# A change to a kernel

A Trainium2 kernel in raw Bass. Each change is traced through the code before it is run; then its result is given, and at the end why.

## The inputs

The reference program's inputs, by name, type and shape:

~~~text
x: float32 [625, 1024]
src: int32 [10625]
dst: int32 [10625]
edge_type_8: int32 [10625]
edge_weight: float32 [10625]
L0_gnn_W: float32 [1024, 1024]
L0_mix_Wq: float32 [1024, 1024]
L0_mix_Wk: float32 [1024, 1024]
L0_mix_Wv: float32 [1024, 1024]
L0_mix_proj: float32 [1024, 256]
L0_ffn_router_w: float32 [1024, 16]
L0_ffn_router_b: float32 [16]
L0_ffn_w_gate: float32 [16, 1024, 1408]
L0_ffn_w_up: float32 [16, 1024, 1408]
L0_ffn_w_down: float32 [16, 1408, 1024]
L0_ffn_sw_gate: float32 [1024, 1408]
L0_ffn_sw_up: float32 [1024, 1408]
L0_ffn_sw_down: float32 [1408, 1024]
L1_gnn_weight: float32 [8, 1024, 1024]
L1_gnn_root: float32 [1024, 1024]
L1_gnn_bias: float32 [1024]
L1_gnn_w_gate: float32 [2048, 1024]
L1_gnn_b_gate: float32 [1024]
L1_mix_Wqkv: float32 [1024, 3072]
L1_mix_bqkv: float32 [3072]
L1_mix_Wout: float32 [1024, 1024]
L1_mix_bout: float32 [1024]
L1_mix_omega: float32 [64, 256]
L1_ffn_w_router: float32 [1024, 8]
L1_ffn_w1: float32 [8, 1024, 64]
L1_ffn_w3: float32 [8, 1024, 64]
L1_ffn_w2: float32 [8, 64, 1024]
L1_ffn_ws1: float32 [1024, 64]
L1_ffn_ws3: float32 [1024, 64]
L1_ffn_ws2: float32 [64, 1024]
~~~

## The kernel

This version passes the check below. Parts that the changes do not touch are left out, as marked.

~~~python
import concourse.bass as bass
from concourse import mybir
ALU = mybir.AluOpType
ACT = mybir.ActivationFunctionType
F32 = mybir.dt.float32
F32R = mybir.dt.float32r
BF16 = mybir.dt.bfloat16
I32 = mybir.dt.int32
U32 = mybir.dt.uint32
U16 = mybir.dt.uint16
AX = mybir.AxisListType.X
N, D, T, TP = 625, 1024, 5, 125
NT, H = 628, 314
KD = D // 128
EC = 85
NCH, NBK = 123, 40
# ... lines 17 to 24 left out
        self.name, self.sem, self.step, self.n, self.at = name, nc.alloc_semaphore(name), step, 0, {}
    def up(self, *keys):
        self.n += self.step
        for k in keys:
            self.at[k] = self.n
        return self.sem, self.step
class Quiet:
# ... lines 32 to 36 left out
    def snap(self, *a, **k):
        return 0
# ... lines 39 to 41 left out
    def wait_ge(self, sig, *key):
        v = sig.n if not key else sig.at.get(key[0], 0) if self.counting else sig.at[key[0]]
        if v > self.had.get(sig.name, 0):
            self.e.wait_ge(sig.sem, v)
            self.had[sig.name] = v
class Banks:
    def __init__(self, nc):
        self.ps = nc.alloc_psum_tensor("ps", [128, 8, 512], F32)
        self.emptied = [Sig(nc, f"bank{b}_emptied") for b in range(8)]
        self.begin()
    def begin(self):
        self.next, self.held, self.group, self.need, self.outs = 0, set(), {}, {}, {}
# ... lines 54 to 56 left out
        for key, got in self.group.items():
# ... lines 58 to 62 left out
    def take(self, key, n=1, wide=1):
        got, at = [], self.next
        for i in range(8):
            b = (self.next + i) % 8
            if len(got) == n:
                break
            if b in self.held or (wide == 2 and (b % 2 or b + 1 in self.held)):
                continue
            got.append(b)
            at = (b + wide) % 8
        assert len(got) == n, key
        self.next = at
        self.need[key] = [[self.last[b + j] for j in range(wide) if self.last[b + j]] for b in got]
        for i, b in enumerate(got):
            for j in range(wide):
                self.last[b + j] = (self.emptied[b], ("all", key, i))
        self.group[key] = got
        return got
    def before(self, key, i=None):
        return self.need[key][i] if i is not None else [x for y in self.need[key] for x in y]
    def out(self, key, i=0, tag=None):
        self.outs.setdefault((key, i), []).append(tag)
        return self.emptied[self.group[key][i]].sem, 1
    def done(self, key, i=0, tag=None):
        return self.emptied[self.group[key][i]], (key, i, tag)
    def empty(self, key, i=0):
        return self.emptied[self.group[key][i]], ("all", key, i)
    def one(self, b, rows=128, a=0, n=512):
        return self.ps[0:rows, b, a:a + n]
    def two(self, b, rows=slice(0, 128)):
        return self.ps[rows, b:b + 2, 0:H]
    def halves(self, b, rows=128):
        return [self.one(b, rows, 0, H), self.one(b + 1, rows, 0, H)]
class Chunk:
    def __init__(self, key, src, n, region, keep=None, pool=False):
        self.key, self.src, self.n, self.region, self.keep, self.pool = key, src, n, region, keep, pool
class Weights:
    def __init__(self, m):
        self.m, self.all, self.of = m, [], {}
    def add(self, key, src, n, region, **how):
        self.of[key] = len(self.all)
        self.all.append(Chunk(key, src, n, region, **how))
    def place(self, raws, rings):
        for r in range(3):
            mine = [c for c in self.all if c.region == r]
            was, held, slot = {}, {}, 0
# ... lines 109 to 129 left out
        self.nc, self.base, self.size = nc, (nc.sbuf_base + 31) // 32 * 32, size
        nc.alloc_sbuf_tensor("slab", [128, size // 4], F32)
    def at(self, name, off, n, dt=F32):
        assert off % 32 == 0 and off + n * (2 if dt in (BF16, U16) else 4) <= self.size, (name, off, n)
        return self.nc.alloc_sbuf_tensor_at(name, [128, n], dt, offset=self.base + off)[:, :]
def mm(e, out, l, r, start, stop):
    return e.matmul(out, l, r, start=start, stop=stop, skip_group_check=True)
# ... lines 137 to 142 left out
def tt(e, out, x, y, op):
    return e.tensor_tensor(out, x, y, op)
def ts(e, out, x, s1, s2, op0, op1=None):
    return e.tensor_scalar(out, x, s1, s2, op0) if op1 is None else e.tensor_scalar(out, x, s1, s2, op0, op1)
def stt(e, out, x, s, y, op0, op1):
    return e.scalar_tensor_tensor(out=out, in0=x, scalar=s, in1=y, op0=op0, op1=op1)
def lo_of(e, lo, src, hi):
    return e.tensor_tensor(lo, src, hi.bitcast(F32), ALU.subtract)
def rows(ap, k):
    return ap.rearrange("p (t d) -> p t d", t=k)
def two(ap):
    return ap.rearrange("p (i n) -> p i n", i=2)
def W2(a, lo, hi, half):
    return a[lo * 128:hi * 128, half * 512:(half + 1) * 512].rearrange("(k p) c -> p k c", p=128)
class Program:
    def __init__(self, nc, a, out):
        self.nc, self.a, self.out = nc, a, out
        self.memory(nc)
        m = self.m
# ... lines 162 to 168 stand in the diff
        self.sigs = {}
        self.units = []
        for f0 in range(0, FB, 2):
            fbs = list(range(f0, min(f0 + 2, FB)))
# ... lines 173 to 175 left out
        self.x = m["x"][0:TP, :]
# ... lines 177 to 183 stand in the diff
        self.oR1 = o; o += 2 * 5120 * 4
        self.oR2 = o; o += 2 * 5024 * 4 + 64
        self.oR3 = o; o += 40352
        self.oX = o; o += 5120 * 4
# ... lines 188 to 191 left out
        def at(name, off, n, dt=F32):
            m[name] = M.at(name, off, n, dt)
# ... lines 194 to 196 left out
        R1, R2, R3, U, W = self.oR1, self.oR2, self.oR3, self.oU, self.oW
# ... lines 198 to 222 left out
        for i in range(2):
            at(f"od{i}", U + 12576 + i * 2528, NT, F32R)
            for j, n in enumerate(("lc", "lh", "ll")):
                at(f"{n}{i}", (U + 17632 if i == 0 else R3 + 12544) + j * 512, 128, F32R)
        at("soh", R2, NBK * EC, BF16)
        at("ssc", R2 + 6816, NBK * EC, BF16)
# ... lines 229 to 244 stand in the diff
        at("xin", R1, 1024)
        pair("xe0", R3, KD * C0)
        pair("xe1", R3 + 6272, KD * C0)
        pair("heT", R3 + 12544, FB * C0)
# ... lines 249 to 290 left out
        def small(name, n, dt=F32):
            at(name, o[0], n, dt)
            o[0] += (n * (2 if dt == BF16 else 4) + 31) // 32 * 32
# ... lines 294 to 299 left out
        small("zrow", 128)
        small("ones", 128, F32R)
# ... lines 302 to 317 stand in the diff
        small("dat", EC * 4)
        small("bkr", NCH + 1)
        at("ei", R2 + 27776, 3 * EC, I32)
        for n in ("kvf0", "kvf1"):
            at(n, S1, 256)
            S1 += 1024
# ... lines 324 to 330 stand in the diff
        small("r1", T)
        small("r2", T)
        small("nrm", T)
# ... lines 334 to 346 left out
    def s(self, name):
        if name not in self.sigs:
            self.sigs[name] = Sig(self.nc, name)
        return self.sigs[name]
    def landed(self, name):
        name = "landed_" + name
        if name not in self.sigs:
            self.sigs[name] = Sig(self.nc, name, 16)
        return self.sigs[name]
    def weights(self):
        a, m = self.a, self.m
        W = self.W = Weights(m)
# ... lines 359 to 495 left out
    def gpsimd(self, e):
        q = Line(e, self.counting)
# ... lines 498 to 508 stand in the diff
        e.dma_start(m["w"][0:TP, :], a["edge_weight"].rearrange("(p c) -> p c", p=TP)).then_inc(*self.landed("edge_weight").up(0))
        e.dma_start(m["bcol"], a["bcol"]).then_inc(*self.landed("bcol").up(0))
        e.dma_start(m["tri"], a["tri"]).then_inc(*self.landed("tri").up(0))
# ... lines 512 to 517 stand in the diff
                q.wait_ge(self.s("x_plus_xn"), T - 1)
                q.wait_ge(self.landed("placed"), 2 * T - 1)
            elif c.region:
                key = self.last0 if c.region == 1 else self.last1
                q.wait_ge(self.s("product"), key)
                q.wait_ge(*self.low(key))
            dst = c.at.rearrange("p (k c) -> p k c", k=c.src.shape[1]) if len(c.src.shape) == 3 else c.at
            e.dma_start(dst, c.src).then_inc(*self.landed(c.raw).up(c.key))
# ... lines 526 to 534 left out
    def a_high(self, q, key):
        for c in self.W.due(key, self.split):
            q.wait_ge(self.landed(c.raw), c.key)
            self.a_place(q, c)
            q.e.activation(c.hi, c.at, ACT.Copy).then_inc(*self.s("high").up(c.key))
            self.split += 1
# ... lines 541 to 550 left out
    def v_low(self, q, key):
        for c in self.W.due(key, self.split):
            if not c.pool:
                q.wait_ge(self.s("high"), c.key)
                lo_of(q.e, c.lo, c.at, c.hi).then_inc(*self.s("low").up(c.key))
            self.split += 1
# ... lines 557 to 566 left out
    def t_pair(self, q, key):
        b, = self.ps.take(key, 1, 2)
# ... lines 569 to 584 stand in the diff
            for j in range(min(2, nk - 2 * i)):
                k = 2 * i + j
                if ready:
                    q.wait_ge(*ready(k))
                for t in range(T):
                    if k == 0:
                        for emptied in self.ps.before(group, t):
                            q.wait_ge(*emptied)
                    c = slice(j * 512, (j + 1) * 512)
# ... lines 594 to 608 stand in the diff
        self.xd = self.ps.done(group, T - 1)
    def v_stats(self, q, L, t, c):
        o = self.m["st"][0:TP, t * 12 + c * 6:t * 12 + c * 6 + 6]
        i = self.m["x"][0:TP, t * D + c * 512:t * D + (c + 1) * 512]
        q.e.bn_stats(o, i).then_inc(*self.s("stats").up((L, t, c)))
        self.stats_at = (L, t, c)
    def t_features(self, q):
        e, m, ps = q.e, self.m, self.ps
        for n in ("Wk", "Wq"):
            bs = ps.take(n, 4)
# ... lines 619 to 621 left out
            for o in range(KD):
# ... lines 623 to 630 left out
                for k in range(KD):
                    R = [(m["proj_h"][:, k * 256:(k + 1) * 256], m["proj_l"][:, k * 256:(k + 1) * 256])]
# ... lines 633 to 636 left out
        e, m, ps = q.e, self.m, self.ps
        tot = m["ssc"][0:TP, EC - 1:NBK * EC:EC]
        b, = ps.take("counts", 1)
        for emptied in ps.before("counts"):
# ... lines 641 to 662 left out
        e, m, S = q.e, self.m, self.s("sorted")
# ... lines 664 to 764 left out
        self.xd = self.s("stats"), self.stats_at
    def p_sort(self, q):
# ... lines 767 to 781 left out
        for c in range(EC):
            to = bass.IndirectOffsetOnAxis(ap=m["idx"][0:TP, c:c + 1].bitcast(U32), axis=0)
# ... lines 784 to 797 left out
        e, ps = q.e, self.ps
        buf, _ = self.layernorm_of(L)
# ... lines 800 to 809 left out
        e, m, ps = q.e, self.m, self.ps
# ... lines 811 to 825 left out
        e, m, ps = q.e, self.m, self.ps
        buf, keep = self.layernorm_of(L)
        S = self.s("deviation")
# ... lines 829 to 881 left out
        m, ps = self.m, self.ps
# ... lines 883 to 894 left out
        e, m, ps = q.e, self.m, self.ps
        S = self.s("mix0_sums")
# ... lines 897 to 924 left out
        bs = ps.take("kv", 4)
        for emptied in ps.before("kv"):
# ... lines 927 to 936 left out
        for emptied in ps.before("zs"):
# ... lines 938 to 957 left out
        e, m, ps = q.e, self.m, self.ps
        for (group, h, _, x0, x1, hi, _) in self.elu_pieces():
# ... lines 960 to 978 left out
        keys = [(*p[0], p[1]) for p in self.elu_pieces()]
# ... lines 980 to 982 left out
        e, m, ps = q.e, self.m, self.ps
        for (group, h, src, x0, x1, hi, lo) in self.elu_pieces():
# ... lines 985 to 1021 left out
        self.xd = ps.done(("num", 1), T - 1)
    def t_adjacency(self, q):
        e, m, ps = q.e, self.m, self.ps
# ... lines 1025 to 1037 left out
        e, m, ps = q.e, self.m, self.ps
# ... lines 1039 to 1050 left out
        e, m, ps, regs = q.e, self.m, self.ps, self.regs
# ... lines 1052 to 1135 left out
        e, m, ps = q.e, self.m, self.ps
# ... lines 1137 to 1180 left out
        e, m, ps, S = q.e, self.m, self.ps, self.s("routed")
# ... lines 1182 to 1191 left out
            ins = ts(e, lt, src, m["bcol"][:, 32:33], None, ALU.add) if R == 0 else e.tensor_copy(lt, src)
# ... lines 1193 to 1234 left out
        e, m, S = q.e, self.m, self.s("routed")
# ... lines 1236 to 1247 left out
        e, m, ps, S = q.e, self.m, self.ps, self.s("routed")
# ... lines 1249 to 1300 left out
        e, m, ps = q.e, self.m, self.ps
# ... lines 1302 to 1318 left out
        e, m, ps = q.e, self.m, self.ps
# ... lines 1320 to 1342 left out
        e, m, ps = q.e, self.m, self.ps
# ... lines 1344 to 1372 left out
        ps, xin = self.ps, self.m["xin"]
        bs = ps.take(("enter", x), 2)
        for emptied in ps.before(("enter", x)):
# ... lines 1376 to 1381 left out
        ps = self.ps
        bs = ps.take((n, x), 3)
        for emptied in ps.before((n, x)):
# ... lines 1385 to 1394 left out
        ps = self.ps
        bs = ps.take(("turn", x), 3)
        for emptied in ps.before(("turn", x)):
# ... lines 1398 to 1403 left out
    def t_down(self, q, x):
        ps = self.ps
        bs = ps.take(("down", x), 2)
        for emptied in ps.before(("down", x)):
# ... lines 1408 to 1410 left out
        for f in range(FB):
            hi, lo = self.t_chunk(q, ("wd", x, f))
            L = tuple(self.m["heT_" + j][:, f * C0:(f + 1) * C0] for j in "hl")
# ... lines 1414 to 1417 left out
        e, m, ps = q.e, self.m, self.ps
# ... lines 1419 to 1463 left out
    def a_entered(self, q, x, j):
        hi, _, src = self.entered(x, j)
# ... lines 1466 to 1471 left out
    def v_entered(self, q, x, j):
        hi, lo, src = self.entered(x, j)
# ... lines 1474 to 1479 left out
    def a_turned(self, q, x, j):
        hi, _, src = self.turned(x, j)
# ... lines 1482 to 1485 left out
    def v_turned(self, q, x, j):
        hi, lo, src = self.turned(x, j)
# ... lines 1488 to 1500 left out
        e, m, ps = q.e, self.m, self.ps
# ... lines 1502 to 1545 left out
        m, ps = self.m, self.ps
# ... lines 1547 to 1562 left out
    def p_experts(self, q):
# ... lines 1564 to 1566 left out
        for i in range(2 * T):
            q.wait_ge(self.s("normalized"), (1, i // 2))
            to = bass.IndirectOffsetOnAxis(ap=m["sdi"][0:TP, i:i + 1].bitcast(U32), axis=0)
# ... lines 1570 to 1577 left out
        q.wait_ge(self.s("product"), ("wd", E0 - 1, FB - 1))
# ... lines 1579 to 1581 left out
        for i in range(2 * T):
            if i > 6:
                q.wait_ge(self.s("combined"), i - 7)
            of = bass.IndirectOffsetOnAxis(ap=m["sgi"][0:TP, i:i + 1].bitcast(U32), axis=0)
# ... lines 1586 to 1632 stand in the diff
        q.wait_ge(S)
        tt(e, slot, slot, same[:, 1:NCH + 1], ALU.mult).then_inc(*S.up())
# ... lines 1635 to 1665 stand in the diff
        q.wait_ge(*self.T_ready(2))
        self.t_trn(q, ("qkv", 8))
        self.t_trn(q, ("qkv", 0))
# ... lines 1669 to 1682 stand in the diff
            q.wait_ge(*ps.done(("qkv", 16 + p)))
            vf = m["oT"][:, 7 * NT:8 * NT]
# ... lines 1685 to 1709 stand in the diff
        bs = ps.take(key, 3)
        for emptied in ps.before(key):
# ... lines 1712 to 1717 left out
    def t_queries(self, q, p, s):
        m, ps = self.m, self.ps
        key = ("q", p, s)
        bs = ps.take(key, 2, 2)
        for emptied in ps.before(key):
            q.wait_ge(*emptied)
        q.wait_ge(self.s("z_low"), ("zq", p))
        for c2 in range(2):
            R = [tuple(m["zq_" + j][:, s * NT + i * H:s * NT + (i + 1) * H] for j in "hl") for i in range(2)]
            ins = mm3(q.e, ps.halves(bs[c2]), self.om(s, c2 * 128, (c2 + 1) * 128), R, True, True)
        ins.then_inc(*self.s("attention_sums").up(key))
    def t_values(self, q, p, s):
        m, ps = self.m, self.ps
        key = ("kv", p, s)
        b, = ps.take(key, 1)
        for emptied in ps.before(key):
# ... lines 1734 to 1737 left out
        for t in range(T):
            L = tuple(m["va_" + j][0:TP, t * 256 + s * 128:t * 256 + (s + 1) * 128] for j in "hl")
            R = [tuple(m[f"kp{s}_{j}"][0:TP, t * 256:(t + 1) * 256] for j in "hl")]
# ... lines 1741 to 1743 left out
        ps = self.ps
        key = ("kw", p, s)
        b, = ps.take(key, 1)
        for emptied in ps.before(key):
# ... lines 1748 to 1752 left out
    def t_attend(self, q, p, s):
        m, ps = self.m, self.ps
        key = ("out", p, s)
        outs = self.t_pair(q, key)
        q.wait_ge(*ps.done(("kw", p, s), 0, "low"))
        q.wait_ge(self.s("feature_low"), ("q", p, s))
        for c2 in range(2):
            L = tuple(m[f"kw{s}_{j}"][:, c2 * 128:(c2 + 1) * 128] for j in "hl")
            R = [tuple(m[f"qp{s}_{j}"][:, c2 * NT + i * H:c2 * NT + (i + 1) * H] for j in "hl") for i in range(2)]
# ... lines 1762 to 1764 left out
        ps = self.ps
# ... lines 1766 to 1773 left out
    def a_feature(self, q, kind, p, s):
        e, m, ps = q.e, self.m, self.ps
        dst, cut, et = self.feature_of(kind, p, s)
# ... lines 1777 to 1782 left out
        for i, (c, src) in enumerate(self.pieces(kind, p, s)):
            shape = two if kind == "q" else (lambda z: z)
            e.activation(shape(cut(et, c)), src, ACT.Exp).then_inc(*self.s("feature").up((kind, p, s, i)))
            e.activation(shape(cut(m[dst + "_h"], c)), src, ACT.Exp).then_inc(*ps.out((kind, p, s), i))
    def v_feature(self, q, kind, p, s):
        m, ps = self.m, self.ps
        dst, cut, et = self.feature_of(kind, p, s)
# ... lines 1790 to 1794 left out
    def a_z(self, q, nm, p):
        e, m, ps = q.e, self.m, self.ps
        col = (8 if nm == "zk" else 0) + p
        bias = m["bcol"][:, col:col + 1]
        zf = m["et0" if nm == "zk" else "et1"][:, 0:2 * NT].rearrange("p (s i n) -> p s i n", s=2, i=2)
        A, B = slice(0, 64), slice(64, 128)
# ... lines 1801 to 1812 left out
        e, m, ps = q.e, self.m, self.ps
# ... lines 1814 to 1822 left out
    def a_attention(self, q):
        e, m, ps = q.e, self.m, self.ps
# ... lines 1825 to 1833 left out
        self.a_high(q, ("qkv", 8))
        self.a_z(q, "zk", 0)
        self.a_high(q, ("qkv", 0))
        self.a_z(q, "zq", 0)
# ... lines 1838 to 1847 stand in the diff
            if p:
                q.wait_ge(self.s("turned_values"), p - 1)
# ... lines 1850 to 1858 stand in the diff
                if p:
                    q.wait_ge(self.s("attention_sums"), ("kv", p - 1, 1))
# ... lines 1861 to 1895 stand in the diff
        return hi, lo, self.ps.one(self.ps.group["v", p][i], TP, 0, (tb - ta) * 128).rearrange("p (t z c) -> p t z c", t=tb - ta, z=2)
    def a_part(self, q, k):
        q.wait_ge(self.s("attended"), 6 if k < 4 else 7)
        q.wait_ge(self.s("attention_sums"), ("q", 7, 1) if k < 4 else ("out", 7, 1))
        q.e.activation(self.m[f"oh{k}"], self.m["oT"][:, k * NT:(k + 1) * NT], ACT.Copy).then_inc(*self.s("out_high").up(k))
    def v_part(self, q, k):
        q.wait_ge(self.s("out_high"), k)
        lo_of(q.e, self.m[f"ol{k}"], self.m["oT"][:, k * NT:(k + 1) * NT], self.m[f"oh{k}"]).then_inc(*self.s("out_low").up(k))
# ... lines 1904 to 1929 left out
        m, ps = self.m, self.ps
# ... lines 1931 to 1938 left out
    def v_attention(self, q):
        e, m, ps = q.e, self.m, self.ps
# ... lines 1941 to 1943 left out
        self.v_low(q, ("qkv", 8))
        self.v_z(q, "zk", 0)
        self.v_low(q, ("qkv", 0))
        self.v_z(q, "zq", 0)
# ... lines 1948 to 1995 stand in the diff
# ... lines 1996 to 1999 left out
    def t_rel(self, q, r, o):
        key = ("rel", r, o)
        outs = self.t_pair(q, key)
# ... lines 2003 to 2011 left out
    def t_count_in(self, q, r):
        m = self.m
        outs = self.t_pair(q, ("in", r))
# ... lines 2015 to 2020 left out
    def t_sums(self, q, r):
        e, m = q.e, self.m
        q.wait_ge(self.landed("norm_by_nodes"), 1)
        for k in range(KD):
            outs = self.t_pair(q, (("agg", r), k))
# ... lines 2026 to 2033 left out
    def a_relations(self, q):
        e, m, ps = q.e, self.m, self.ps
        ua = m["ua"]
        for i, (n, b) in enumerate((("nh", "nat_h"), ("nl", "nat_l"))):
            q.wait_ge(self.s("attention_sums"), ("out", 7, 1))
# ... lines 2039 to 2048 stand in the diff
# ... lines 2049 to 2055 left out
            for o in range(KD):
                self.a_high(q, ("rel", r, o))
# ... lines 2058 to 2063 stand in the diff
        if r:
            q.wait_ge(*ps.done((("agg", r - 1), KD - 1)))
        else:
            q.wait_ge(self.s("product"), ("Wout", 1, 3))
        ts(q.e, two(m["icnt"]), ps.two(ps.group["in", r][0]), 2.0, None, ALU.max).then_inc(*ps.out(("in", r)))
        q.wait_ge(*ps.done(("in", r)))
        q.e.reciprocal(m["icnt"], m["icnt"]).then_inc(*self.s("over_count").up(r))
    def v_mean(self, q, r, k):
        m, ps = self.m, self.ps
        q.wait_ge(self.s("aggregated"), (("agg", r), k))
        q.wait_ge(self.s("over_count"), r)
        if r or k > 1:
            was = (r, k - 2) if k > 1 else (r - 1, KD - 2 + k)
# ... lines 2077 to 2083 stand in the diff
        c = slice(k * NT, (k + 1) * NT)
        q.wait_ge(self.s("mean_high"), (r, k))
        lo_of(q.e, m["T_l"][:, c], m[f"ta{k % 2}"], m["T_h"][:, c]).then_inc(*self.s("mean_low").up((r, k)))
# ... lines 2087 to 2103 stand in the diff
                if k < KD:
# ... lines 2105 to 2107 left out
            for o in range(KD):
# ... lines 2109 to 2111 left out
                q.wait_ge(self.s("product"), key)
                q.wait_ge(*ps.done(("rel", r - 1, o) if r else ("root", o)))
                tt(e, uo, ps.two(ps.group[key][0]), uo, ALU.add).then_inc(*ps.out(key))
                if r == 7:
                    c = slice(o * NT, (o + 1) * NT)
                    q.wait_ge(self.s("u_high"), o)
                    lo_of(e, m["uT_l"][:, c], ua[:, c], m["uT_h"][:, c]).then_inc(*self.s("u_low").up(o))
# ... lines 2119 to 2124 stand in the diff
            if r:
                q.wait_ge(self.s("counts"), r - 1)
            steps = rows(m["steps"][0:TP, :], T)
            e.dma_start(steps, self.d_adj[r * N:(r + 1) * N, :].rearrange("(s p) n -> p s n", p=TP)).then_inc(*self.landed("steps").up(r))
# ... lines 2129 to 2131 left out
            e.tensor_tensor(rows(self.counts(r)[0:TP, :], T)[:, :, 0:NT - 1], steps[:, :, 1:NT], steps[:, :, 0:NT - 1], ALU.subtract).then_inc(*self.s("counts").up(r))
    def t_gate(self, q):
        e, m, ps = q.e, self.m, self.ps
        for o in range(KD):
            outs = self.t_pair(q, ("z", o))
# ... lines 2137 to 2150 left out
    def t_back(self, q, o):
        ps = self.ps
        bs = ps.take(("back", o), 2)
        for emptied in ps.before(("back", o)):
# ... lines 2155 to 2160 left out
        e, m, ps = q.e, self.m, self.ps
# ... lines 2162 to 2173 left out
    def v_gate(self, q):
        e, m, ps = q.e, self.m, self.ps
        t0, t1, t2 = (m[n] for n in ("t0", "t1", "t2"))
        G = self.s("gate")
        for o in range(KD):
# ... lines 2179 to 2184 left out
            else:
                q.wait_ge(self.s("product"), ("rel", 7, KD - 1))
            tt(e, t2, m["TG_h"][:, c].bitcast(F32), m["TG_l"][:, c].bitcast(F32), ALU.add).then_inc(*G.up())
            q.wait_ge(G)
            q.wait_ge(self.s("tanh"), o)
            tt(e, t1, t1, t2, ALU.subtract).then_inc(*G.up())
            q.wait_ge(G)
            q.wait_ge(*ps.done(("z", o)))
            tt(e, t1, t1, t0, ALU.mult).then_inc(*G.up())
# ... lines 2194 to 2200 stand in the diff
    def v_back(self, q, o):
        ps = self.ps
        bs = ps.group["back", o]
        xv = rows(self.x, T)[:, :, o * 128:(o + 1) * 128]
        q.wait_ge(self.s("back"), o)
        q.wait_ge(*self.xd)
        tt(q.e, xv[:, 0:4, :], ps.one(bs[0], TP).rearrange("p (t c) -> p t c", t=4), xv[:, 0:4, :], ALU.add).then_inc(*ps.out(("back", o), 0))
        tt(q.e, xv[:, 4, :], ps.one(bs[1], TP, 0, 128), xv[:, 4, :], ALU.add).then_inc(*ps.out(("back", o), 1))
        self.xd = ps.done(("back", o), 1)
# ... lines 2210 to 2230 left out
    def t_weigh(self, q, j):
        m = self.m
        outs = self.t_pair(q, ("cwj", j))
# ... lines 2234 to 2241 left out
        e, m, ps = q.e, self.m, self.ps
# ... lines 2243 to 2266 left out
        e, m, ps = q.e, self.m, self.ps
# ... lines 2268 to 2299 left out
        e, m, S = q.e, self.m, self.s("routed")
# ... lines 2301 to 2310 left out
def _arrays(i):
# ... lines 2312 to 2322 left out
    sel = np.zeros((128, NF1 * 128), np.float32)
    for c in range(9 * 64):
        sel[c // 64, c] = 1.0
# ... lines 2326 to 2337 stand in the diff
    w3 = np.concatenate([f["L1_ffn_w3"].transpose(1, 0, 2).reshape(D, 512), f["L1_ffn_ws3"]], axis=1)
# ... lines 2339 to 2345 stand in the diff
        "swd": f["L0_ffn_sw_down"], "wg": f["L0_ffn_w_gate"], "wu": f["L0_ffn_w_up"], "wd": f["L0_ffn_w_down"],
        "rel": np.stack([cb(w) for w in f["L1_gnn_weight"]]), "root": cb(f["L1_gnn_root"]),
        "gate": cb(f["L1_gnn_w_gate"]).reshape(8, 128, 2, 1024).transpose(0, 2, 1, 3),
# ... lines 2349 to 2367 left out
~~~

## The check

Each version is built for the chip and then run in the instruction-level simulator with its race detector on. The run must end, and the outputs must be finite and agree with the reference within bounds. A version can fail by a data race, a semaphore race, a deadlock, NaN or inf, wrong values, a read of memory that it has not written, or a refusal by the build. The simulator fills memory that was never written with NaN and refuses most reads of bytes that still belong to an earlier tile.

## Change 1, to the kernel above

~~~diff
--- before.py
+++ after.py
@@ -162,7 +162,6 @@
         self.d = {n: nc.dram_tensor("scr_" + n, (128, 5120), F32).ap() for n in ("nh", "nl", "th", "tl")}
         self.d_edges = nc.dram_tensor("scr_edges", (128 * NCH, 4), F32).ap()
         self.d_adj = nc.dram_tensor("scr_adj", ((NBK + 1 + NCH) * TP, NT), F32).ap()
-        self.d_x = nc.dram_tensor("scr_x", (TP, T * D), F32).ap()
         self.ei = nc.dram_tensor("scr_ei", (E0 * C0 + 2 * N, D), F32).ap()
         self.eo = nc.dram_tensor("scr_eo", (E0 * C0, D), F32).ap()
         self.ps = Banks(nc)
@@ -177,7 +176,7 @@
         self.ident, self.iota = m["cst"][:, 0:128], m["cst"][:, 128:128 + NT]
         self.weights()
         self.regs = [nc.alloc_register(mybir.EngineType.DVE, f"adj{i}") for i in range(8)]
-        self.slots = [nc.alloc_register(mybir.EngineType.Pool, f"slot{i}") for i in range(8)]
+        self.slots = [nc.alloc_register(mybir.EngineType.SP, f"slot{i}") for i in range(4)]
     def memory(self, nc):
         M = Memory(nc, SLAB)
         o = 0
@@ -229,16 +228,12 @@
         at("smk", R2 + 13632, NBK * EC, BF16)
         at("st1", R2 + 13632, NBK * EC)
         at("dg", R2 + 13632, NCH + 1, F32R)
-        X = self.oX
         for i in range(4):
-            at(f"bod{i}", X + i * 1280, NT, BF16)
-            at(f"blc{i}", X + 5120 + i * 256, 128, BF16)
-            at(f"acc{i}", X + 6144 + i * 2528, NT)
-        at("seb", X + 16256, NCH * 4)
-        at("bias", X + 18240, NCH)
-        at("same", X + 18752, NCH + 1)
-        at("bslot", X + 19264, NCH)
-        at("brows", X + 19776, NCH, I32)
+            at(f"acc{i}", R3 + 20224 + i * 2528, NT)
+        for i in range(6):
+            at(f"bod{i}", R3 + 30336 + i * 1280, NT, BF16)
+        for i in range(8):
+            at(f"blc{i}", R3 + 38016 + i * 256, 128, BF16)
         at("steps", R3, T * NT)
         at("icnt", R3 + 12576, NT)
         at("xn", R1, 5120)
@@ -302,16 +297,19 @@
         small("trib", 128, BF16)
         small("oneb", 128, BF16)
         spair("om", 512)
-        self.brow_at = o[0]
-        small("brow", 1280)
-        B = self.brow_at
+        B = o[0]
+        small("et1", 1280)
+        at("seb", B, NCH * 4)
+        at("bias", B + 1984, NCH)
+        at("same", B + 2496, NCH + 1)
+        at("bslot", B + 3008, NCH)
+        at("brows", B + 3520, NCH, I32)
         at("ta0", B, NT)
         at("ta1", B + 2528, NT)
         at("se", B, NCH * 4)
         pair("sw", B + 1984, NCH)
         at("off", B + 3008, 2 * NCH, I32)
         at("idx", B + 4000, EC, I32)
-        at("et1", B, 1280)
         S1 = o[0]
         for n in ("srcf", "dstf", "typf", "w", "bk", "blk"):
             small(n, EC)
@@ -324,7 +322,7 @@
         at("kw1_h", S0, 256, F32R)
         at("kw1_l", S1, 256, F32R)
         assert S1 + 1024 <= o[0]
-        small("bcol", 6 * 8)
+        small("bcol", 7 * 8)
         small("st", T * 12)
         small("mv", T * 2)
         small("r0", T)
@@ -498,11 +496,12 @@
         self.p_sort(q)
         self.p_adjacency(q)
         self.p_experts(q)
-        self.p_attention(q)
+        self.p_tallies(q)
         self.p_relations(q)
     def sync(self, e):
         q = Line(e, self.counting)
         a, m = self.a, self.m
+        blocks = list(self.blocks())
         for i, n in enumerate(("src", "dst", "edge_type_8")):
             e.dma_start(m["ei"][0:TP, i * EC:(i + 1) * EC], a[n].rearrange("(p c) -> p c", p=TP)).then_inc(*self.landed(n).up(0))
         e.dma_start(m["cst"], a["cst"]).then_inc(*self.landed("cst").up(0))
@@ -512,6 +511,11 @@
         for c in self.W.all:
             if c.key == ("Wq", 0):
                 e.dma_start(rows(self.x, T), a["x"].rearrange("(t p) d -> p t d", p=TP)).then_inc(*self.landed("x").up(0))
+            n = self.W.of[c.key] - self.W.of["Wout", 0, 0] - 4
+            if 0 <= n < 16:
+                self.s_store_tallies(q, [*blocks[n - 1][2][3:], *blocks[n][2][:3]] if n else blocks[n][2][:3])
+            elif n == 16:
+                self.s_store_tallies(q, blocks[15][2][3:])
             if c.raw_over:
                 q.wait_ge(*self.low(c.raw_over.key))
             elif c.region == 1 and c.raw in ("er0", "er1"):
@@ -569,16 +573,21 @@
         for emptied in self.ps.before(key):
             q.wait_ge(*emptied)
         return self.ps.halves(b)
-    def t_trn(self, q, key, name="T"):
+    def t_trn(self, q, key, name="T", slot=None):
         outs = self.t_pair(q, key)
         hi, lo = self.t_chunk(q, key)
         for k in range(KD):
             c = slice(k * 128, (k + 1) * 128)
             ins = mm3(q.e, outs, (hi[:, c], lo[:, c]), self.Tk(k, name), k == 0, k == KD - 1)
-        ins.then_inc(*self.s("product").up(key))
-    def t_nat(self, q, name, h, nk, lhs, ready=None, more=()):
+            if k == KD - 1:
+                ins.then_inc(*self.s("product").up(key))
+            if slot is not None:
+                self.t_tally(q, slot + k)
+    def t_nat(self, q, name, h, nk, lhs, ready=None, more=(), slot=None):
         group = (name, *more, h)
         bs = self.ps.take(group, T)
+        if slot is not None:
+            self.ps.held = set(bs)
         for i in range((nk + 1) // 2):
             key = (name, *more, h, i)
             hi, lo = self.t_chunk(q, key)
@@ -594,15 +603,19 @@
                     ins = mm3(q.e, [self.ps.one(bs[t], TP)], lhs(k, t), [(hi[:, c], lo[:, c])], k == 0, k == nk - 1)
                     if k == nk - 1:
                         ins.then_inc(*self.s("product").up((*group, "t", t), key))
-            if k < nk - 1:
-                ins.then_inc(*self.s("product").up(key))
+                    elif t == T - 1 and j == min(2, nk - 2 * i) - 1:
+                        ins.then_inc(*self.s("product").up(key))
+                    if slot is not None:
+                        self.t_tally(q, slot + k * T + t)
+        self.ps.held = set()
+    def v_add_x1(self, q, group, h, t):
+        c = slice(t * D + h * 512, t * D + (h + 1) * 512)
+        q.wait_ge(self.s("product"), (*group, "t", t))
+        q.wait_ge(*self.xd)
+        tt(q.e, self.x[:, c], self.ps.one(self.ps.group[group][t], TP), self.x[:, c], ALU.add).then_inc(*self.ps.out(group, t))
     def v_add_x(self, q, group, h, stats=None):
-        e = q.e
         for t in range(T):
-            c = slice(t * D + h * 512, t * D + (h + 1) * 512)
-            q.wait_ge(self.s("product"), (*group, "t", t))
-            q.wait_ge(*self.xd)
-            tt(e, self.x[:, c], self.ps.one(self.ps.group[group][t], TP), self.x[:, c], ALU.add).then_inc(*self.ps.out(group, t))
+            self.v_add_x1(q, group, h, t)
             if stats is not None:
                 q.wait_ge(*self.ps.done(group, t))
                 self.v_stats(q, stats, t, h)
@@ -1586,47 +1599,63 @@
             e.indirect_dma_start(m[f"yg{i % 7}"][0:TP, :], None, self.eo[:, :], of).then_inc(*self.landed(f"gathered{i % 7}").up(i))
     def om(self, s, a, b):
         return tuple(self.m["om_" + j][:, s * 256 + a:s * 256 + b] for j in "hl")
-    def tally(self, p, i):
-        n = 2 * (9 * p + i - 4)
-        return range(max(n, 0), min(n + 2, NCH))
-    def t_tally(self, q, p, i):
+    def blocks(self):
+        keys = [("Wout", h, i) for h in range(2) for i in range(4)] + [("root", o) for o in range(KD)]
+        n = 0
+        for b, key in enumerate(keys):
+            size = 10 if b < 8 else 8
+            yield b, key, [c for c in range(n - 21, n + size - 21) if 0 <= c < NCH]
+            n += size
+    def tally_halves(self, c):
+        ps = self.ps
+        if c + 21 < 80:
+            return [(i, slice(i * H, (i + 1) * H), ps.one(ps.group["tally", c][i], TP, 0, H)) for i in range(2)]
+        return [(0, slice(0, NT), ps.two(ps.group["tally", c][0], slice(0, TP)))]
+    def t_tally(self, q, slot):
+        m, ps = self.m, self.ps
+        c = slot - 21
+        if not 0 <= c < NCH:
+            return
+        if slot < 80:
+            bs = ps.take(("tally", c), 2)
+        else:
+            b, = ps.take(("tally", c), 1, 2)
+            bs = [b, b + 1]
+        for emptied in ps.before(("tally", c)):
+            q.wait_ge(*emptied)
+        q.wait_ge(self.s("chunk_sources"), c)
+        q.wait_ge(self.s("chunk_signs"), c)
+        for h in range(2):
+            ins = mm(q.e, ps.one(bs[h], TP, 0, H), m[f"blc{c % 8}"][:, 0:TP], m[f"bod{c % 6}"][:, h * H:(h + 1) * H], True, True)
+        ins.then_inc(*self.s("tallied").up(c))
+    def a_signs(self, q, chunks):
         m = self.m
-        for c in self.tally(p, i):
-            outs = self.t_pair(q, ("tally", c))
-            q.wait_ge(self.s("chunk_sources"), c)
-            q.wait_ge(self.s("chunk_signs"), c)
-            for h in range(2):
-                ins = mm(q.e, outs[h][0:TP], m[f"blc{c % 4}"][:, 0:TP], m[f"bod{c % 4}"][:, h * H:(h + 1) * H], True, True)
-            ins.then_inc(*self.s("tallied").up(c))
-    def a_tally(self, q, p, i):
-        m = self.m
-        for c in self.tally(p, i + 1):
+        for c in chunks:
             q.wait_ge(self.s("chunk_bias"), 0)
-            if c > 3:
-                q.wait_ge(self.s("tallied"), c - 4)
-            q.e.activation(m[f"bod{c % 4}"], self.iota, ACT.Sign, bias=m["bias"][:, c:c + 1]).then_inc(*self.s("chunk_signs").up(c))
-    def v_tally(self, q, p, i):
+            if c > 5:
+                q.wait_ge(self.s("tallied"), c - 6)
+            q.e.activation(m[f"bod{c % 6}"], self.iota, ACT.Sign, bias=m["bias"][:, c:c + 1]).then_inc(*self.s("chunk_signs").up(c))
+    def v_tally(self, q, c):
         m, ps = self.m, self.ps
-        if (p, i) == (0, 2):
-            self.v_slots(q)
-        for c in self.tally(p, i):
-            acc, was = m[f"acc{c % 4}"][0:TP, :], m[f"acc{(c - 1) % 4}"][0:TP, :]
-            q.wait_ge(self.s("tallied"), c)
-            if c > 3:
-                q.wait_ge(self.landed(f"tally{c % 4}"), c - 4)
-            src = ps.two(ps.group["tally", c][0], slice(0, TP))
+        acc, was = m[f"acc{c % 4}"][0:TP, :], m[f"acc{(c - 1) % 4}"][0:TP, :]
+        q.wait_ge(self.s("tallied"), c)
+        if c > 3:
+            q.wait_ge(self.landed(f"tally{c % 4}"), c - 4)
+        for i, cut, src in self.tally_halves(c):
+            shape = two if len(src.shape) == 3 else (lambda z: z)
             if c:
-                q.wait_ge(*ps.done(("tally", c - 1)))
-                ins = stt(q.e, two(acc), two(was), m["same"][0:TP, c:c + 1], src, ALU.mult, ALU.add)
+                for j, _, _ in self.tally_halves(c - 1):
+                    q.wait_ge(*ps.done(("tally", c - 1), j))
+                ins = stt(q.e, shape(acc[:, cut]), shape(was[:, cut]), m["same"][0:TP, c:c + 1], src, ALU.mult, ALU.add)
             else:
-                q.wait_ge(self.landed("x_kept"), 0)
-                ins = q.e.tensor_copy(two(acc), src)
-            ins.then_inc(*ps.out(("tally", c)))
+                q.wait_ge(self.s("attended"), 7)
+                ins = q.e.tensor_copy(acc[:, cut], src)
+            ins.then_inc(*ps.out(("tally", c), i))
     def v_slots(self, q):
         e, m, S = q.e, self.m, self.s("slots")
         bkr, nxt = m["bkr"][0:TP, 0:NCH], m["bkr"][0:TP, 1:NCH + 1]
         same, slot = m["same"][0:TP, :], m["bslot"][0:TP, :]
-        q.wait_ge(self.landed("x_kept"), 0)
+        q.wait_ge(self.s("feature_low"), ("q", 7, 1))
         e.memset(same[:, 0:1], 0.0).then_inc(*S.up())
         tt(e, same[:, 1:NCH + 1], bkr, nxt, ALU.is_equal).then_inc(*S.up())
         stt(e, slot, self.iota[0:TP, 0:NCH], float(NBK + 1), bkr, ALU.add, ALU.subtract).then_inc(*S.up())
@@ -1635,31 +1664,30 @@
         q.wait_ge(S)
         tt(e, slot, slot, bkr, ALU.add).then_inc(*S.up())
         q.wait_ge(S)
-        ts(e, m["brows"][0:TP, :], slot, float(TP), m["bcol"][0:TP, 33:34], ALU.mult, ALU.add).then_inc(*S.up("rows"))
+        ts(e, m["brows"][0:TP, :], slot, float(TP), None, ALU.mult).then_inc(*S.up("rows"))
         q.wait_ge(self.landed("chunks_again"), 0)
         ts(e, m["bias"], m["seb"].rearrange("p (c f) -> p c f", f=4)[:, :, 1], -1.0, -0.5, ALU.mult, ALU.add).then_inc(*self.s("chunk_bias").up(0))
-    def p_attention(self, q):
+    def p_tallies(self, q):
         e, m = q.e, self.m
         seb = m["seb"].rearrange("p (c f) -> p c f", f=4)
-        q.wait_ge(self.s("normalized"), (2, T - 1))
-        e.dma_start(self.d_x, self.x).then_inc(*self.landed("x_kept").up(0))
-        q.wait_ge(self.landed("x_kept"), 0)
+        q.wait_ge(self.s("feature_low"), ("q", 7, 1))
         e.dma_start(m["seb"], self.d_edges.rearrange("(p c) f -> p (c f)", p=128)).then_inc(*self.landed("chunks_again").up(0))
         q.wait_ge(self.landed("chunks_again"), 0)
-        for c in range(NCH + 2):
-            if c < NCH:
-                if c > 3:
-                    q.wait_ge(self.s("tallied"), c - 4)
-                e.tensor_scalar(m[f"blc{c % 4}"], self.iota[:, 0:128], seb[:, c, 0:1], None, ALU.is_equal).then_inc(*self.s("chunk_sources").up(c))
-            if c > 1:
-                c -= 2
-                q.wait_ge(*self.ps.done(("tally", c)))
-                q.wait_ge(self.s("slots"), "rows")
-                to = bass.IndirectOffsetOnAxis(ap=m["brows"][0:TP, c:c + 1].bitcast(U32), axis=0)
-                e.indirect_dma_start(self.d_adj, to, m[f"acc{c % 4}"][0:TP, :], None).then_inc(*self.landed(f"tally{c % 4}").up(c))
-        for i in range(4):
-            q.wait_ge(self.landed(f"tally{i}"), NCH - 1 - (NCH - 1 - i) % 4)
-        e.dma_start(self.x, self.d_x).then_inc(*self.landed("x_back").up(0))
+        for c in range(NCH):
+            if c > 7:
+                q.wait_ge(self.s("tallied"), c - 8)
+            else:
+                q.wait_ge(self.s("attended"), 7)
+            e.tensor_scalar(m[f"blc{c % 8}"], self.iota[:, 0:128], seb[:, c, 0:1], None, ALU.is_equal).then_inc(*self.s("chunk_sources").up(c))
+    def s_store_tallies(self, q, chunks):
+        e, m = q.e, self.m
+        for c in chunks:
+            q.wait_ge(self.s("slots"), "rows")
+            e.reg_load(self.slots[c % 4], m["brows"][0:1, c:c + 1])
+            v = e.snap(self.slots[c % 4], min_val=0, max_val=(NBK + NCH) * TP)
+            for i, _, _ in self.tally_halves(c):
+                q.wait_ge(*self.ps.done(("tally", c), i))
+            e.dma_start(self.d_adj[bass.ds(v, TP), :], m[f"acc{c % 4}"][0:TP, :]).then_inc(*self.landed(f"tally{c % 4}").up(c))
     def t_attention(self, q):
         e, m, ps = q.e, self.m, self.ps
         q.wait_ge(*self.low(("om", 0)))
@@ -1669,14 +1697,10 @@
         for p in range(8):
             self.t_keys(q, p, 0)
             self.t_queries(q, p, 0)
-            self.t_tally(q, p, 0)
             if p:
                 self.t_attend(q, p - 1, 1)
-            self.t_tally(q, p, 1)
             self.t_trn(q, ("qkv", 16 + p))
-            self.t_tally(q, p, 2)
             self.t_keys(q, p, 1)
-            self.t_tally(q, p, 3)
             bs = ps.take(("v", p), 2)
             for emptied in ps.before(("v", p)):
                 q.wait_ge(*emptied)
@@ -1685,25 +1709,20 @@
             for t in range(T):
                 ins = e.transpose(ps.one(bs[t // 4], TP, (t % 4) * 128, 128), vf[:, t * TP:(t + 1) * TP], self.ident)
             ins.then_inc(*self.s("turned_values").up(p))
-            self.t_tally(q, p, 4)
             if p < 7:
                 self.t_trn(q, ("qkv", 9 + p))
-            self.t_tally(q, p, 5)
             self.t_queries(q, p, 1)
-            self.t_tally(q, p, 6)
             self.t_values(q, p, 0)
             if p < 7:
                 self.t_trn(q, ("qkv", 1 + p))
-            self.t_tally(q, p, 7)
             self.t_turn_values(q, p, 0)
             self.t_values(q, p, 1)
-            self.t_tally(q, p, 8)
             self.t_attend(q, p, 0)
             self.t_turn_values(q, p, 1)
         self.t_attend(q, 7, 1)
         oh = lambda k, t: tuple(m[f"o{j}{k}"][:, t * TP:(t + 1) * TP] for j in "hl")
-        self.t_nat(q, "Wout", 0, KD, oh, lambda k: (self.s("out_low"), k))
-        self.t_nat(q, "Wout", 1, KD, oh)
+        self.t_nat(q, "Wout", 0, KD, oh, lambda k: (self.s("out_low"), k), slot=0)
+        self.t_nat(q, "Wout", 1, KD, oh, slot=40)
     def t_keys(self, q, p, s):
         m, ps = self.m, self.ps
         key = ("k", p, s)
@@ -1838,10 +1857,8 @@
         for p in range(8):
             self.a_feature(q, "k", p, 0)
             self.a_feature(q, "q", p, 0)
-            self.a_tally(q, p, 0)
             if p:
                 self.a_out(q, p - 1, 1)
-            self.a_tally(q, p, 1)
             self.a_high(q, ("qkv", 16 + p))
             vf = m["oT"][:, 7 * NT:8 * NT]
             q.wait_ge(self.s("product"), ("qkv", 16 + p))
@@ -1850,9 +1867,7 @@
             else:
                 q.wait_ge(self.landed("kept_norm"), 3)
             e.activation(two(vf), ps.two(ps.group["qkv", 16 + p][0]), ACT.Identity, bias=m["bcol"][:, 40 + p:41 + p]).then_inc(*ps.out(("qkv", 16 + p)))
-            self.a_tally(q, p, 2)
             self.a_feature(q, "k", p, 1)
-            self.a_tally(q, p, 3)
             for i in range(2):
                 hi, _, src = self.va(p, i)
                 q.wait_ge(self.s("turned_values"), p)
@@ -1861,35 +1876,25 @@
                 else:
                     q.wait_ge(self.s("halves_of_va"), 1)
                 e.activation(hi, src, ACT.Copy).then_inc(*ps.out(("v", p), i, "high"))
-            self.a_tally(q, p, 4)
             if p < 7:
                 self.a_high(q, ("qkv", 9 + p))
                 self.a_z(q, "zk", p + 1)
-            self.a_tally(q, p, 5)
             self.a_feature(q, "q", p, 1)
-            self.a_tally(q, p, 6)
             if p == 7:
                 for k in range(4):
                     self.a_part(q, k)
             self.a_kvf(q, p, 0)
             if p < 7:
                 self.a_high(q, ("qkv", 1 + p))
-            self.a_tally(q, p, 7)
             self.a_kw(q, p, 0)
             if p < 7:
                 self.a_z(q, "zq", p + 1)
             self.a_kvf(q, p, 1)
-            self.a_tally(q, p, 8)
             self.a_out(q, p, 0)
             self.a_kw(q, p, 1)
         self.a_out(q, 7, 1)
         for k in range(4, 8):
             self.a_part(q, k)
-        q.wait_ge(self.s("feature_low"), ("q", 7, 1))
-        e.dma_start(m["brow"][0:TP, 0:D], self.a["bout"].partition_broadcast(TP)).then_inc(*self.landed("brow").up(0))
-        for h in range(2):
-            for i in range(4):
-                self.a_high(q, ("Wout", h, i))
     def va(self, p, i):
         ta, tb = ((0, 4), (4, 5))[i]
         hi, lo = (self.m["va_" + j][0:TP, :].rearrange("p (t z c) -> p t z c", t=T, z=4)[:, ta:tb, 0:4:3, :] for j in "hl")
@@ -1948,48 +1953,35 @@
         for p in range(8):
             self.v_feature(q, "k", p, 0)
             self.v_feature(q, "q", p, 0)
-            self.v_tally(q, p, 0)
             if p:
                 self.v_tail(q, p - 1)
-            self.v_tally(q, p, 1)
             self.v_low(q, ("qkv", 16 + p))
-            self.v_tally(q, p, 2)
             self.v_feature(q, "k", p, 1)
-            self.v_tally(q, p, 3)
             for i in range(2):
                 hi, lo, src = self.va(p, i)
                 q.wait_ge(*ps.done(("v", p), i, "high"))
                 lo_of(e, lo, src, hi).then_inc(*ps.out(("v", p), i, "low"))
-            self.v_tally(q, p, 4)
             if p < 7:
                 self.v_low(q, ("qkv", 9 + p))
                 self.v_z(q, "zk", p + 1)
-            self.v_tally(q, p, 5)
             self.v_feature(q, "q", p, 1)
-            self.v_tally(q, p, 6)
             if p == 7:
                 for k in range(4):
                     self.v_part(q, k)
             if p < 7:
                 self.v_low(q, ("qkv", 1 + p))
-            self.v_tally(q, p, 7)
             self.v_kw(q, p, 0)
             if p < 7:
                 self.v_z(q, "zq", p + 1)
-            self.v_tally(q, p, 8)
             self.v_out(q, p, 0)
             self.v_kw(q, p, 1)
         self.v_tail(q, 7)
         for k in range(4, 8):
             self.v_part(q, k)
-        self.xd = self.landed("x_back"), 0
-        for h in range(2):
-            for i in range(4):
-                self.v_low(q, ("Wout", h, i))
-            self.v_add_x(q, ("Wout", h), h)
+        self.v_slots(q)
     def t_relations(self, q):
         for o in range(KD):
-            self.t_trn(q, ("root", o))
+            self.t_trn(q, ("root", o), slot=80 + 8 * o)
         self.t_count_in(q, 0)
         for r in range(8):
             self.t_sums(q, r)
@@ -2039,10 +2031,14 @@
             q.wait_ge(self.s("out_low"), 7)
             q.wait_ge(self.landed("kept_norm"), 3)
             e.dma_start(m[b][0:TP, :].bitcast(F32), self.d[n][0:TP, :]).then_inc(*self.landed("norm_by_nodes").up(i))
-        for o in range(KD):
-            self.a_high(q, ("root", o))
-            q.wait_ge(self.s("product"), ("root", o))
-            e.activation(two(ua[:, o * NT:(o + 1) * NT]), ps.two(ps.group["root", o][0]), ACT.Identity, bias=m["bcol"][:, 16 + o:17 + o]).then_inc(*ps.out(("root", o)))
+        blocks = list(self.blocks())
+        for b, key, _ in blocks:
+            if b > 8:
+                self.a_root(q, b - 9)
+            self.a_high(q, key)
+            if b < 15:
+                self.a_signs(q, blocks[b + 1][2])
+        self.a_root(q, 7)
         for r in range(8):
             for k in range(KD):
                 q.wait_ge(*ps.done((("agg", r), k)))
@@ -2058,6 +2054,11 @@
                 if r == 7:
                     q.wait_ge(*ps.done(("rel", 7, o)))
                     e.activation(m["uT_h"][:, o * NT:(o + 1) * NT], ua[:, o * NT:(o + 1) * NT], ACT.Copy).then_inc(*self.s("u_high").up(o))
+    def a_root(self, q, o):
+        m, ps = self.m, self.ps
+        q.wait_ge(self.s("product"), ("root", o))
+        q.wait_ge(self.s("product"), ("Wout", 1, 3))
+        q.e.activation(two(m["ua"][:, o * NT:(o + 1) * NT]), ps.two(ps.group["root", o][0]), ACT.Identity, bias=m["bcol"][:, 16 + o:17 + o]).then_inc(*ps.out(("root", o)))
     def v_over(self, q, r):
         m, ps = self.m, self.ps
         q.wait_ge(self.s("counted_in"), r)
@@ -2077,7 +2078,8 @@
             q.wait_ge(self.s("mean_high"), was)
             q.wait_ge(self.s("mean_low"), was)
         else:
-            q.wait_ge(self.s("x_plus_bias"), T - 1)
+            for i in range(4):
+                q.wait_ge(self.landed(f"tally{i}"), NCH - 1 - (NCH - 1 - i) % 4)
         tt(q.e, two(m[f"ta{k % 2}"]), ps.two(ps.group[("agg", r), k][0]), two(m["icnt"]), ALU.mult).then_inc(*ps.out((("agg", r), k)))
     def v_mean_low(self, q, r, k):
         m = self.m
@@ -2087,17 +2089,18 @@
     def v_relations(self, q):
         e, m, ps = q.e, self.m, self.ps
         ua = m["ua"]
-        q.wait_ge(self.landed("brow"), 0)
-        for t in range(T):
-            c = slice(t * D, (t + 1) * D)
-            q.wait_ge(*self.xd)
-            tt(e, self.x[:, c], self.x[:, c], m["brow"][0:TP, 0:D], ALU.add).then_inc(*self.s("x_plus_bias").up(t))
-        self.xd = self.s("x_plus_bias"), T - 1
-        for o in range(KD):
-            self.v_low(q, ("root", o))
-            if o == 2:
+        for b, key, chunks in self.blocks():
+            if b == 9:
                 q.wait_ge(self.s("attention_sums"), ("out", 7, 1))
                 e.memset(m["ones"].bitcast(F32), 1.0).then_inc(*self.s("ones_again").up(0))
+            for i in range(max(len(chunks), 3, T if b in (4, 8) else 0)):
+                if b in (4, 8) and i < T:
+                    self.v_add_x1(q, ("Wout", b // 4 - 1), b // 4 - 1, i)
+                if i < len(chunks):
+                    self.v_tally(q, chunks[i])
+                if i == 2:
+                    self.v_low(q, key)
+        self.xd = ps.done(("Wout", 1), T - 1)
         for r in range(8):
             self.v_over(q, r)
             for k in range(KD + 1):
@@ -2119,6 +2122,8 @@
     def p_relations(self, q):
         e, m = q.e, self.m
         q.wait_ge(self.s("product"), ("Wout", 1, 3))
+        for i in range(4):
+            q.wait_ge(self.landed(f"tally{i}"), NCH - 1 - (NCH - 1 - i) % 4)
         for r in range(2):
             e.memset(self.counts(r)[0:TP, NT - 1:T * NT:NT].bitcast(I32), 0).then_inc(*self.s("counts").up())
         for r in range(8):
@@ -2194,7 +2199,7 @@
             q.wait_ge(G)
             if o > 1:
                 q.wait_ge(self.s("back"), o - 2)
-            tt(e, m[f"t3{o % 2}"], t1, t2, ALU.add).then_inc(*self.s("gated").up(o))
+            stt(e, m[f"t3{o % 2}"], t1, m["bcol"][:, 48 + o:49 + o], t2, ALU.add, ALU.add).then_inc(*self.s("gated").up(o))
             if o:
                 self.v_back(q, o - 1)
         self.v_back(q, KD - 1)
@@ -2326,12 +2331,13 @@
     half = np.full((64, 256), -0.5, np.float32)
     om = f["L1_mix_omega"]
     om2 = np.concatenate([np.concatenate([om, half], axis=0), np.concatenate([half, om], axis=0)], axis=1)
-    bc = np.zeros((128, 48), np.float32)
+    bc = np.zeros((128, 56), np.float32)
     bqkv = f["L1_mix_bqkv"]
     bc[:, 0:16] = bqkv[0:2048].reshape(16, 128).T
     bc[:, 16:24] = f["L1_gnn_bias"].reshape(8, 128).T
     bc[:, 24:32] = f["L1_gnn_b_gate"].reshape(8, 128).T
     bc[:, 40:48] = bqkv[2048:].reshape(8, 128).T
+    bc[:, 48:56] = f["L1_mix_bout"].reshape(8, 128).T
     bc[:, 33] = np.arange(128)
     bc[0:16, 32] = f["L0_ffn_router_b"]
     w1 = np.concatenate([f["L1_ffn_w1"].transpose(1, 0, 2).reshape(D, 512), f["L1_ffn_ws1"]], axis=1)
@@ -2339,7 +2345,7 @@
     w2 = np.concatenate([f["L1_ffn_w2"].reshape(512, D), f["L1_ffn_ws2"], np.zeros((64, D), np.float32)], axis=0)
     r = {
         "x": f["x"], "cst": cst, "tri": tri, "src": f["src"], "dst": f["dst"], "edge_type_8": f["edge_type_8"],
-        "edge_weight": f["edge_weight"], "bcol": bc, "bout": f["L1_mix_bout"], "om": om2,
+        "edge_weight": f["edge_weight"], "bcol": bc, "om": om2,
         "proj": f["L0_mix_proj"].reshape(2, 4, 128, 256).transpose(0, 2, 1, 3).reshape(2, 128, 1024),
         "Wk": cb(f["L0_mix_Wk"]), "Wq": cb(f["L0_mix_Wq"]), "WvT": f["L0_mix_Wv"].T, "W0": f["L0_gnn_W"],
         "rw": cb(padc(f["L0_ffn_router_w"], 128))[0], "swg": cb(f["L0_ffn_sw_gate"]), "swu": cb(f["L0_ffn_sw_up"]),
~~~

### Trace

1. The hunks, in order.
- `scr_x` is dropped. `slots` becomes four SP registers.
- `acc`, `bod` (6) and `blc` (8) move to R3+20224. `seb`, `bias`, `same`, `bslot` and `brows` move into `et1`'s bytes.
- `bcol` grows from 48 to 56 columns, and `bout` moves into columns 48 to 55.
- SP gains `s_store_tallies` between weight loads.
- `t_trn` and `t_nat` gain `slot`, and `t_nat` sets `ps.held`. `v_add_x1` is split out.
- `blocks`, `tally_halves`, `t_tally`, `a_signs` and `v_tally` are rewritten. `p_attention` becomes `p_tallies`.
- Tally calls leave the attention loops. `a_relations` and `v_relations` walk the 16 blocks. The bias add moves to `v_gate`.

2. Bytes in R3. `acc` spans 20224 to 30336, `bod` adds 6*1280 and ends at 38016, and `blc` adds 8*256 and ends at 40064. The region holds 40352, and `steps` (12560 bytes) and `icnt` (ending at 15088) lie below. The new tiles do not overlap each other. Other tenants of R3 are in left-out lines.

3. Bytes in `et1`. `brows` ends at 3520+492=4012 of 5120. `seb` is loaded after `feature_low ("q",7,1)`, and `v_slots` waits for the same key. `ta0` and `ta1` overwrite this space; `v_mean` now waits for the last `landed` of each of `tally0` to `tally3`. Each store follows its `reg_load` and the tally, and each tally follows its sign and source operands. This reuse is ordered.

4. Addresses of the stores. `brows` is now slot*125, read from partition 0. The largest slot is 41+122=163, so the largest start is 20375 and the end 20500, exactly the 164*125 rows of `d_adj`. The address check closes.

5. The bias. `stt(..., t1, bcol[:, 48+o], t2, ADD, ADD)` adds one value per feature before the turn back into x, where the old code added it to x directly. The [128,1] pointer scalar is legal on VectorE. The sum reaching x is the same, provided x is only added to between; the printed relation code does no more than that.

6. The block order. Block 2 covers slots 20 to 29, so its chunks are 0 to 8, because c = slot-21. `v_low(key)` runs at i == 2, after three tallies that are computed inside the same PE block. Does that block `t_chunk`? It depends on whether `W.due` runs ahead of the key, which is left out. SP's offset of four chunks fits such a lead, so nothing is concluded here.

7. The PSUM banks during Wout half 0. `bs = self.ps.take(group, T)` takes five banks; call them 0 to 4, relative to the start. `next` becomes 5 and `held` is {0,1,2,3,4}. This numbering takes no other hold to be active at entry, which the printed lines agree with.
 Tally c takes two banks from {5,6,7}:
- c=0 takes 5,6 and leaves `next` 7.
- c=1 takes 7,5 and leaves `next` 6.
- c=2 takes 6,7 and leaves `next` 0.
- c=3 finds 0 to 4 held and takes 5,6 again.
 The period is three. Half 0 runs slots 0 to 39, so its last tally is c=18. Since 18 mod 3 is 0, that tally takes 5,6 and leaves `next` 7.

8. The start of Wout half 1. After half 0, `self.ps.held = set()`. The next `take` of five starts at 7 and returns 7,0,1,2,3, leaving `next` 4. The first product, t=0, uses bank 7, last used by tally 17. `v_tally(17)` belongs to block 3 (chunks 9 to 18), so DVE has emptied it before block 4. Then `t_tally(q, 40)` runs for c=19 with `held` {7,0,1,2,3}. `take(("tally", 19), 2)` starts at bank 4 and returns 4,5.

9. Who last used bank 4? `self.last[b + j] = (self.emptied[b], ("all", key, i))` was set by the take of `("Wout", 0)` with i=4, and no tally of half 0 could take bank 4 because it was held. So `for emptied in ps.before(("tally", c))` makes PE wait until the accumulator of t=4 is emptied. The only instruction that empties it is `v_add_x1` with h=0, t=4, through `then_inc(*self.ps.out(group, t))`.

10. Where does DVE issue that add? Block 4 has n=40, so its chunks are range(19,29), and the loop runs i from 0 to 9:
- i=0: `v_add_x1(..., 0)`, then `v_tally(19)`.
- i=1: add of t=1, then `v_tally(20)`.
- i=4: add of t=4.
 `v_tally(19)` begins with `q.wait_ge(self.s("tallied"), c)` with c=19. That increment sits on the second matmul of tally 19, which PE issues only after its wait on bank 4. Thus PE waits for the add of t=4, and DVE stands four trips before it, waiting for tally 19.

11. Can another line break the cycle? The `emptied` semaphore of bank 4 is separate from the other banks', and the wait names the count after the t=4 add, so an earlier increment cannot meet it. ACT and Pool do not empty Wout banks. `Line.had` skips only a count already waited for. DVE's stream has no earlier call for t=4: the old `v_add_x` loop left `v_attention`, and `v_add_x1` for h=0 appears only in block 4. The Trainium skill describes engines as independent streams meeting only through semaphores, and VectorE's queue as strict FIFO, so the later add cannot overtake the wait.

12. Remaining places. After slot 80 tallies use a pair of banks with `wide=2` and one `two` view, and `tally_halves` matches, so widths agree. `blc` waits for `tallied c-8` with eight buffers, and `bod` for `c-6` with six. SP's store waits for every half of `acc`, and rewriting `acc` waits for store c-4. These close. The later adds in block 8 come after the stop.

13. Forecast. The layout, address and operand checks close. The cycle of steps 8 to 10 is fixed by the issue order and the bank rotation, so it is met on every schedule, even if `due` runs far ahead. Block 4 should leave PE, then DVE, then SP and ACT waiting for ever, before any output exists.

Verdict before the run: it deadlocks (chance of passing: 4 in 100).

### Result

The version deadlocked.

~~~text
DeadlockException: Deadlock detected!
simulate(): machine quiescent with 21 timeline(s) still parked — deadlock:
  core 0 I-11378: parked on SemWait { wait: SyncWait { sync_type: semaphore, id: 100, ant_name: Some("bank0_emptied"), wait_mode: sem_ge_imm, wait_value: Some(142), wait_reg: None }, receive_overhead_ns: 12 }
  core 0 I-21904: parked on SemWait { wait: SyncWait { sync_type: semaphore, id: 139, ant_name: Some("tallied"), wait_mode: sem_ge_imm, wait_value: Some(20), wait_reg: None }, receive_overhead_ns: 8 }
  core 0 I-26557: parked on SemWait { wait: SyncWait { sync_type: semaphore, id: 139, ant_name: Some("tallied"), wait_mode: sem_ge_imm, wait_value: Some(20), wait_reg: None }, receive_overhead_ns: 11 }
  core 0 I-28836: parked on SemWait { wait: SyncWait { sync_type: semaphore, id: 139, ant_name: Some("tallied"), wait_mode: sem_ge_imm, wait_value: Some(20), wait_reg: None }, receive_overhead_ns: 35 }
[cut]
~~~

## Trying a fix

Steps 8 to 10 hold: I-11378 is PE, wanting `bank0_emptied` 142; the `tallied` 20 waits include DVE's for tally 19. Block 8 repeats that slip. Root blocks add two: tally 62 retakes root 0's unheld pair, and `a_root` follows signs that need later tallies.

~~~diff
--- before.py
+++ after.py
@@ -576,4 +576,7 @@
     def t_trn(self, q, key, name="T", slot=None):
         outs = self.t_pair(q, key)
+        if slot is not None:
+            b, = self.ps.group[key]
+            self.ps.held = {b, b + 1}
         hi, lo = self.t_chunk(q, key)
         for k in range(KD):
@@ -584,4 +587,6 @@
             if slot is not None:
                 self.t_tally(q, slot + k)
+        if slot is not None:
+            self.ps.held = set()
     def t_nat(self, q, name, h, nk, lhs, ready=None, more=(), slot=None):
         group = (name, *more, h)
@@ -2034,10 +2039,9 @@
         blocks = list(self.blocks())
         for b, key, _ in blocks:
-            if b > 8:
-                self.a_root(q, b - 9)
             self.a_high(q, key)
+            if b > 7:
+                self.a_root(q, b - 8)
             if b < 15:
                 self.a_signs(q, blocks[b + 1][2])
-        self.a_root(q, 7)
         for r in range(8):
             for k in range(KD):
@@ -2094,7 +2098,8 @@
                 q.wait_ge(self.s("attention_sums"), ("out", 7, 1))
                 e.memset(m["ones"].bitcast(F32), 1.0).then_inc(*self.s("ones_again").up(0))
-            for i in range(max(len(chunks), 3, T if b in (4, 8) else 0)):
-                if b in (4, 8) and i < T:
-                    self.v_add_x1(q, ("Wout", b // 4 - 1), b // 4 - 1, i)
+            if b in (4, 8):
+                for t in range(T):
+                    self.v_add_x1(q, ("Wout", b // 4 - 1), b // 4 - 1, t)
+            for i in range(max(len(chunks), 3)):
                 if i < len(chunks):
                     self.v_tally(q, chunks[i])
~~~

All five adds now precede tallies 19 and 59, and their products need neither tally. Holding the root pair leaves three pairs for the tallies. `a_root` now needs only signs issued one block earlier, so tally 67 can reuse root 0's pair before signs 73 and 74 wait for tallies 67 and 68. The lead of `W.due`, the left-out weight slots and a later race remain the risks. Chance of passing: 66 in 100.

The patched version passed the check.

The pass confirms the patched version as a whole, which was not run on a chip; neither the hold nor the `a_root` move was tried alone. The patch cures the bank cycles. It gives up interleaving adds with tallies in blocks 4 and 8, one pair for the tallies in each root block, and issuing the next block's first signs before the root product. That I-11378 is PE is inferred: the message names no engine.

## Why change 1 failed

The rule is in the code. A tally that takes a bank first waits until the bank's previous owner is emptied, so on the emptying engine, which works in issue order, that emptying has to stand before any wait for the tally. Before the change, tallies ran only inside the attention loops, not between the matmuls of an accumulation. All `Wout` adds followed the last tally.

The root blocks need two further rules. A bank pair that is still accumulating has to be held. Otherwise the pair rotation gives it to a tally, whose wait then stands before the root's own stop.

With the pair held, the next root's first tally takes the old pair. `a_root` therefore has to stand before the signs that wait for that tally. In the failing version it stood after all signs of the next block, the last two of which wait for that block's first two tallies.

A chip would hang too: the Trainium skill (Debugging Trainium Hangs) names unsatisfiable semaphore waits as a cause.

The trace in hindsight. The forecast was right. Steps 7 to 10 decided it, and their numbers hold on a recount. The result fits step 7's assumption that no other hold was active. Step 6 left `W.due` open. The patched version keeps `v_low(key)` at `i == 2` and passes, so the low parts that PE needs before a block's third tally are ready before that block's own `v_low`.

Step 12 checked that widths and buffer counts agree, but it did not rotate the pairs. After slot 80 `t_trn` held nothing, so of four pairs the root had one and three tallies took the others. The tally at k=3, c=62 for `("root", 0)`, came back to the root's own pair. Its wait needed the root product signalled at k=7. Step 12 also did not set the order of `a_root` and `a_signs` against that rotation, so its "These close" is false for the `bod` wait: signs 73 and 74 wait for tallies 67 and 68 and stand before `a_root` of root 0. It also left unsaid that block 8 has the cycle of block 4: tally 59 takes the banks of t=1 and t=2 of `Wout` half 1, whose adds stand after DVE's wait for tally 59. These faults lay behind the first stop and were found by reading; no run showed them separately.

To carry over. When work using rotating PSUM banks is interleaved into an accumulation, hold the accumulating banks, or show that the rotation cannot come back to them before they are done, and step the bank rotation across every hand-over between groups. Check that each reused bank's emptying is issued before anything on its engine that waits for the work that reuses it.
